# Replacing the per-engine hardware loop of the four-stage tile pipeline with full unrolling, and dropping the helper tensor and copies that served the loop

A Trainium2 kernel in raw Bass, reviewed for correctness before it was run.

## The reference

~~~python
import numpy as np
import jax
import jax.numpy as jnp
def _softmax(x, axis=-1):
    return jax.nn.softmax(x, axis=axis)
def _gelu(x):
    return jax.nn.gelu(x, approximate=True)
def _silu(x):
    return jax.nn.silu(x)
def _sigmoid(x):
    return jax.nn.sigmoid(x)
def _layernorm(x, axis=-1, eps=1e-05):
    m = jnp.mean(x, axis=axis, keepdims=True)
    v = jnp.var(x, axis=axis, keepdims=True)
    return (x - m) / jnp.sqrt(v + eps)
def _scatter_add(tgt, idx, src, axis=0):
    return tgt.at[idx].add(src)
def _segment_sum(src, seg, n):
    return jax.ops.segment_sum(src, seg, n)
kernel_name = 'mk_pixart_seq_d2_seqx_r4_fd9828'
def setup_inputs(seed: int=0):
    np.random.seed(seed)
    _w = jnp.asarray
    def _rec_inputs():
        import jax
        import jax.numpy as jnp
        _rk = jax.random.key(seed)
        x = 7.22e-05 + 1 * jax.random.normal(jax.random.fold_in(_rk, 1), (4, 1024, 256), jnp.float32)
        _lenS = 1024 - jax.random.randint(jax.random.fold_in(_rk, 7), (4,), 0, max(1, 1024 // 4) + 1, jnp.int32)
        _lenS2 = 77 - jax.random.randint(jax.random.fold_in(_rk, 8), (4,), 0, max(1, 77 // 4) + 1, jnp.int32)
        cond_1024 = 0.000887014 + 1.03683 * jax.random.normal(jax.random.fold_in(_rk, 11), (4, 256), jnp.float32)
        _ctx_1024P = jax.random.normal(jax.random.fold_in(_rk, 12), (4, 16, 256), jnp.float32)
        _ctx_1024c = jax.random.dirichlet(jax.random.fold_in(_rk, 512), 0.3 * jnp.ones((16,), jnp.float32), (4, 77))
        _ctx_1024t = jnp.einsum('bsk,bkd->bsd', _ctx_1024c, _ctx_1024P)
        _ctx_1024t = _ctx_1024t * jax.lax.rsqrt(jnp.mean(jnp.square(_ctx_1024t)) + 1e-12) * 0.953939
        ctx_1024 = 0.00086875 + 0.999764 * (_ctx_1024t + 0.3 * jax.random.normal(jax.random.fold_in(_rk, 612), (4, 77, 256), jnp.float32))
        return (x, cond_1024, ctx_1024)
    x, cond_1024, ctx_1024 = _rec_inputs()
    def _L0_xcond_setup():
        import jax, jax.numpy as jnp
        import numpy as np
        C = 256
        H = 16
        D = C // H
        WIN = 128
        SHIFT = 64
        TOPK = 16
        HID = 1024
        EPS = 1e-06
        def _ln(x):
            x32 = x.astype(jnp.float32)
            m = x32.mean(-1, keepdims=True)
            v = jnp.mean((x32 - m) ** 2, axis=-1, keepdims=True)
            return ((x32 - m) * jax.lax.rsqrt(v + EPS)).astype(x.dtype)
        def _self_attn(h, w_qkv, b_qkv, w_so, b_so):
            B, L, _ = h.shape
            qkv = h @ w_qkv + b_qkv
            qkv = jnp.roll(qkv, -SHIFT, axis=1)
            nw = L // WIN
            qkv = qkv.reshape(B, nw, WIN, 3, H, D)
            q, k, v = (qkv[:, :, :, 0], qkv[:, :, :, 1], qkv[:, :, :, 2])
            scores = jnp.einsum('bnqhd,bnkhd->bnhqk', q, k) / jnp.sqrt(jnp.float32(D)).astype(h.dtype)
            attn = jax.nn.softmax(scores, axis=-1)
            o = jnp.einsum('bnhqk,bnkhd->bnqhd', attn, v).reshape(B, L, C)
            o = jnp.roll(o, SHIFT, axis=1)
            return o @ w_so + b_so
        def _topk_cross_attn(h, ctx, w_q, b_q, w_kv, b_kv, w_co, b_co):
            B, L, _ = h.shape
            Lc = ctx.shape[1]
            q = (h @ w_q + b_q).reshape(B, L, H, D)
            kv = (ctx @ w_kv + b_kv).reshape(B, Lc, 2, H, D)
            k, v = (kv[:, :, 0], kv[:, :, 1])
            scores = jnp.einsum('bqhd,bkhd->bhqk', q, k) / jnp.sqrt(jnp.float32(D)).astype(h.dtype)
            top_s, top_i = jax.lax.top_k(scores, TOPK)
            attn = jax.nn.softmax(top_s, axis=-1)
            v_bh = jnp.transpose(v, (0, 2, 1, 3))
            vg = jnp.take_along_axis(v_bh[:, :, None, :, :], top_i[..., None], axis=3)
            o = jnp.einsum('bhqk,bhqkd->bqhd', attn, vg).reshape(B, L, C)
            return o @ w_co + b_co
        def _swiglu(h, w_m1, b_m1, w_m2, b_m2):
            u = h @ w_m1 + b_m1
            a, b = (u[..., :HID], u[..., HID:])
            return jax.nn.silu(a) * b @ w_m2 + b_m2
        key = jax.random.key(seed)
        ks = jax.random.split(key, 24)
        s = 0.02
        inp = {'x': jax.random.normal(ks[0], (2, 1024, C), jnp.float32), 'mod': jax.random.normal(ks[1], (2, C), jnp.float32), 'context': jax.random.normal(ks[2], (2, 256, C), jnp.float32), 'w_ada': jax.random.normal(ks[3], (C, 9 * C), jnp.float32) * s, 'b_ada': jnp.zeros((9 * C,), jnp.float32), 'w_qkv': jax.random.normal(ks[4], (C, 3 * C), jnp.float32) * s, 'b_qkv': jnp.zeros((3 * C,), jnp.float32), 'w_so': jax.random.normal(ks[5], (C, C), jnp.float32) * s, 'b_so': jnp.zeros((C,), jnp.float32), 'w_q': jax.random.normal(ks[6], (C, C), jnp.float32) * s, 'b_q': jnp.zeros((C,), jnp.float32), 'w_kv': jax.random.normal(ks[7], (C, 2 * C), jnp.float32) * s, 'b_kv': jnp.zeros((2 * C,), jnp.float32), 'w_co': jax.random.normal(ks[8], (C, C), jnp.float32) * s, 'b_co': jnp.zeros((C,), jnp.float32), 'w_m1': jax.random.normal(ks[9], (C, 2 * HID), jnp.float32) * s, 'b_m1': jnp.zeros((2 * HID,), jnp.float32), 'w_m2': jax.random.normal(ks[10], (HID, C), jnp.float32) * s, 'b_m2': jnp.zeros((C,), jnp.float32)}
        return inp
    _L0_xcond_all = _L0_xcond_setup()
    _L0_xcond_in = {k: v for k, v in _L0_xcond_all.items() if k in ('w_ada', 'b_ada', 'w_qkv', 'b_qkv', 'w_so', 'b_so', 'w_q', 'b_q', 'w_kv', 'b_kv', 'w_co', 'b_co', 'w_m1', 'b_m1', 'w_m2', 'b_m2')}
    del _L0_xcond_all
    def _L1_xcond_setup():
        import jax, jax.numpy as jnp
        import numpy as np
        EPS = 1e-05
        def _ada_ln(x, c, W_ss, b_ss):
            mu = jnp.mean(x, axis=-1, keepdims=True)
            var = jnp.mean((x - mu) ** 2, axis=-1, keepdims=True)
            h = (x - mu) / jnp.sqrt(var + EPS)
            ss = jax.nn.silu(c) @ W_ss + b_ss
            scale, bias = jnp.split(ss, 2, axis=-1)
            return (1.0 + scale)[:, None, :] * h + bias[:, None, :]
        key = jax.random.key(seed)
        ks = jax.random.split(key, 12)
        B, Lq, Lkv, H = (8, 512, 128, 256)
        s = 0.02
        return {'x_q': jax.random.normal(ks[0], (B, Lq, H), jnp.float32), 'x_kv': jax.random.normal(ks[1], (B, Lkv, H), jnp.float32), 't_vec': jax.random.normal(ks[2], (B, H), jnp.float32), 'Wq': jax.random.normal(ks[3], (H, H), jnp.float32) * s, 'bq': jnp.zeros((H,), jnp.float32), 'Wkv': jax.random.normal(ks[4], (H, 2 * H), jnp.float32) * s, 'bkv': jnp.zeros((2 * H,), jnp.float32), 'Wp': jax.random.normal(ks[5], (H, H), jnp.float32) * s, 'bp': jnp.zeros((H,), jnp.float32), 'Wss_q': jax.random.normal(ks[6], (H, 2 * H), jnp.float32) * s, 'bss_q': jnp.zeros((2 * H,), jnp.float32), 'Wss_kv': jax.random.normal(ks[7], (H, 2 * H), jnp.float32) * s, 'bss_kv': jnp.zeros((2 * H,), jnp.float32)}
    _L1_xcond_all = _L1_xcond_setup()
    _L1_xcond_in = {k: v for k, v in _L1_xcond_all.items() if k in ('Wq', 'bq', 'Wkv', 'bkv', 'Wp', 'bp', 'Wss_q', 'bss_q', 'Wss_kv', 'bss_kv')}
    del _L1_xcond_all
    return {'x': x, 'cond_1024': cond_1024, 'ctx_1024': ctx_1024, 'L0_xcond_w_ada': _L0_xcond_in['w_ada'], 'L0_xcond_b_ada': _L0_xcond_in['b_ada'], 'L0_xcond_w_qkv': _L0_xcond_in['w_qkv'], 'L0_xcond_b_qkv': _L0_xcond_in['b_qkv'], 'L0_xcond_w_so': _L0_xcond_in['w_so'], 'L0_xcond_b_so': _L0_xcond_in['b_so'], 'L0_xcond_w_q': _L0_xcond_in['w_q'], 'L0_xcond_b_q': _L0_xcond_in['b_q'], 'L0_xcond_w_kv': _L0_xcond_in['w_kv'], 'L0_xcond_b_kv': _L0_xcond_in['b_kv'], 'L0_xcond_w_co': _L0_xcond_in['w_co'], 'L0_xcond_b_co': _L0_xcond_in['b_co'], 'L0_xcond_w_m1': _L0_xcond_in['w_m1'], 'L0_xcond_b_m1': _L0_xcond_in['b_m1'], 'L0_xcond_w_m2': _L0_xcond_in['w_m2'], 'L0_xcond_b_m2': _L0_xcond_in['b_m2'], 'L1_xcond_Wq': _L1_xcond_in['Wq'], 'L1_xcond_bq': _L1_xcond_in['bq'], 'L1_xcond_Wkv': _L1_xcond_in['Wkv'], 'L1_xcond_bkv': _L1_xcond_in['bkv'], 'L1_xcond_Wp': _L1_xcond_in['Wp'], 'L1_xcond_bp': _L1_xcond_in['bp'], 'L1_xcond_Wss_q': _L1_xcond_in['Wss_q'], 'L1_xcond_bss_q': _L1_xcond_in['bss_q'], 'L1_xcond_Wss_kv': _L1_xcond_in['Wss_kv'], 'L1_xcond_bss_kv': _L1_xcond_in['bss_kv']}
def reference(x, cond_1024, ctx_1024, L0_xcond_w_ada, L0_xcond_b_ada, L0_xcond_w_qkv, L0_xcond_b_qkv, L0_xcond_w_so, L0_xcond_b_so, L0_xcond_w_q, L0_xcond_b_q, L0_xcond_w_kv, L0_xcond_b_kv, L0_xcond_w_co, L0_xcond_b_co, L0_xcond_w_m1, L0_xcond_b_m1, L0_xcond_w_m2, L0_xcond_b_m2, L1_xcond_Wq, L1_xcond_bq, L1_xcond_Wkv, L1_xcond_bkv, L1_xcond_Wp, L1_xcond_bp, L1_xcond_Wss_q, L1_xcond_bss_q, L1_xcond_Wss_kv, L1_xcond_bss_kv):
    import jax
    import jax.numpy as jnp
    def _L0_xcond_ref(x, mod, context, w_ada, b_ada, w_qkv, b_qkv, w_so, b_so, w_q, b_q, w_kv, b_kv, w_co, b_co, w_m1, b_m1, w_m2, b_m2):
        import jax, jax.numpy as jnp
        import numpy as np
        C = 256
        H = 16
        D = C // H
        WIN = 128
        SHIFT = 64
        TOPK = 16
        HID = 1024
        EPS = 1e-06
        def _ln(x):
            x32 = x.astype(jnp.float32)
            m = x32.mean(-1, keepdims=True)
            v = jnp.mean((x32 - m) ** 2, axis=-1, keepdims=True)
            return ((x32 - m) * jax.lax.rsqrt(v + EPS)).astype(x.dtype)
        def _self_attn(h, w_qkv, b_qkv, w_so, b_so):
            B, L, _ = h.shape
            qkv = h @ w_qkv + b_qkv
            qkv = jnp.roll(qkv, -SHIFT, axis=1)
            nw = L // WIN
            qkv = qkv.reshape(B, nw, WIN, 3, H, D)
            q, k, v = (qkv[:, :, :, 0], qkv[:, :, :, 1], qkv[:, :, :, 2])
            scores = jnp.einsum('bnqhd,bnkhd->bnhqk', q, k) / jnp.sqrt(jnp.float32(D)).astype(h.dtype)
            attn = jax.nn.softmax(scores, axis=-1)
            o = jnp.einsum('bnhqk,bnkhd->bnqhd', attn, v).reshape(B, L, C)
            o = jnp.roll(o, SHIFT, axis=1)
            return o @ w_so + b_so
        def _topk_cross_attn(h, ctx, w_q, b_q, w_kv, b_kv, w_co, b_co):
            B, L, _ = h.shape
            Lc = ctx.shape[1]
            q = (h @ w_q + b_q).reshape(B, L, H, D)
            kv = (ctx @ w_kv + b_kv).reshape(B, Lc, 2, H, D)
            k, v = (kv[:, :, 0], kv[:, :, 1])
            scores = jnp.einsum('bqhd,bkhd->bhqk', q, k) / jnp.sqrt(jnp.float32(D)).astype(h.dtype)
            top_s, top_i = jax.lax.top_k(scores, TOPK)
            attn = jax.nn.softmax(top_s, axis=-1)
            v_bh = jnp.transpose(v, (0, 2, 1, 3))
            vg = jnp.take_along_axis(v_bh[:, :, None, :, :], top_i[..., None], axis=3)
            o = jnp.einsum('bhqk,bhqkd->bqhd', attn, vg).reshape(B, L, C)
            return o @ w_co + b_co
        def _swiglu(h, w_m1, b_m1, w_m2, b_m2):
            u = h @ w_m1 + b_m1
            a, b = (u[..., :HID], u[..., HID:])
            return jax.nn.silu(a) * b @ w_m2 + b_m2
        m = jax.nn.silu(mod) @ w_ada + b_ada
        sh_msa, sc_msa, g_msa, sh_mca, sc_mca, g_mca, sh_mlp, sc_mlp, g_mlp = [m[:, i * C:(i + 1) * C][:, None, :] for i in range(9)]
        h = _ln(x) * (1 + sc_msa) + sh_msa
        h = _self_attn(h, w_qkv, b_qkv, w_so, b_so)
        x = x + h * g_msa
        h = _ln(x) * (1 + sc_mca) + sh_mca
        h = _topk_cross_attn(h, context, w_q, b_q, w_kv, b_kv, w_co, b_co)
        x = x + h * g_mca
        h = _ln(x) * (1 + sc_mlp) + sh_mlp
        h = _swiglu(h, w_m1, b_m1, w_m2, b_m2)
        x = x + h * g_mlp
        return x
    def _L1_xcond_ref(x_q, x_kv, t_vec, Wq, bq, Wkv, bkv, Wp, bp, Wss_q, bss_q, Wss_kv, bss_kv):
        import jax, jax.numpy as jnp
        import numpy as np
        EPS = 1e-05
        def _ada_ln(x, c, W_ss, b_ss):
            mu = jnp.mean(x, axis=-1, keepdims=True)
            var = jnp.mean((x - mu) ** 2, axis=-1, keepdims=True)
            h = (x - mu) / jnp.sqrt(var + EPS)
            ss = jax.nn.silu(c) @ W_ss + b_ss
            scale, bias = jnp.split(ss, 2, axis=-1)
            return (1.0 + scale)[:, None, :] * h + bias[:, None, :]
        B, Lq, H = x_q.shape
        Lkv = x_kv.shape[1]
        nh = 16
        dh = H // nh
        xq = _ada_ln(x_q, t_vec, Wss_q, bss_q)
        xkv = _ada_ln(x_kv, t_vec, Wss_kv, bss_kv)
        q = (xq @ Wq + bq).reshape(B, Lq, nh, dh)
        kv = (xkv @ Wkv + bkv).reshape(B, Lkv, 2, nh, dh)
        k = kv[:, :, 0]
        v = kv[:, :, 1]
        scores = jnp.einsum('bqhd,bkhd->bhqk', q, k) / jnp.sqrt(jnp.float32(dh))
        attn = jax.nn.softmax(scores, axis=-1)
        out = jnp.einsum('bhqk,bkhd->bqhd', attn, v).reshape(B, Lq, H)
        return x_q + (out @ Wp + bp)
    x = _L0_xcond_ref(x, cond_1024, ctx_1024, L0_xcond_w_ada, L0_xcond_b_ada, L0_xcond_w_qkv, L0_xcond_b_qkv, L0_xcond_w_so, L0_xcond_b_so, L0_xcond_w_q, L0_xcond_b_q, L0_xcond_w_kv, L0_xcond_b_kv, L0_xcond_w_co, L0_xcond_b_co, L0_xcond_w_m1, L0_xcond_b_m1, L0_xcond_w_m2, L0_xcond_b_m2)
    x = _L1_xcond_ref(x, ctx_1024, cond_1024, L1_xcond_Wq, L1_xcond_bq, L1_xcond_Wkv, L1_xcond_bkv, L1_xcond_Wp, L1_xcond_bp, L1_xcond_Wss_q, L1_xcond_bss_q, L1_xcond_Wss_kv, L1_xcond_bss_kv)
    return x
_drawn_inputs = setup_inputs
def setup_inputs(seed=0):
    import zlib
    import numpy as np
    out = dict(_drawn_inputs(seed))
    spreads = {'L0_xcond_b_ada': (0.0, 0.397),
     'L0_xcond_b_qkv': (0.0, 0.8),
     'L0_xcond_b_so': (0.0, 0.375),
     'L0_xcond_b_q': (0.0, 0.8),
     'L0_xcond_b_kv': (0.0, 0.8),
     'L0_xcond_b_co': (0.0, 0.396),
     'L0_xcond_b_m1': (0.0, 0.8),
     'L0_xcond_b_m2': (0.0, 1.426),
     'L1_xcond_bq': (0.0, 2.0),
     'L1_xcond_bkv': (0.0, 0.8),
     'L1_xcond_bp': (0.0, 0.638),
     'L1_xcond_bss_q': (0.0, 2.0),
     'L1_xcond_bss_kv': (0.0, 2.0)}
    factors = {'L0_xcond_w_qkv': 8.0,
     'L0_xcond_w_so': 6.101,
     'L0_xcond_w_q': 7.343,
     'L0_xcond_w_kv': 3.878,
     'L0_xcond_w_co': 3.486,
     'L0_xcond_w_m1': 6.127,
     'L0_xcond_w_m2': 6.11,
     'L1_xcond_Wq': 54.179,
     'L1_xcond_Wss_q': 61.553,
     'L1_xcond_Wkv': 3.826,
     'L1_xcond_Wp': 3.792,
     'L1_xcond_Wss_kv': 8.0}
    for name, (base, spread) in spreads.items():
        noise = np.random.default_rng([zlib.crc32(name.encode()), seed]).standard_normal(out[name].shape)
        drawn = base * np.exp(spread * noise) if base else spread * noise
        out[name] = jnp.asarray(drawn.astype(out[name].dtype))
    for name, factor in factors.items():
        out[name] = (out[name] * factor).astype(out[name].dtype)
    return out
~~~

## The kernel before

This version passed the check below.

Parts that the change does not touch are left out, as marked.

~~~python
from contextlib import ExitStack
import numpy as np
import concourse.bass as bass
from concourse import mybir
F32 = mybir.dt.float32
ALU = mybir.AluOpType
ACT = mybir.ActivationFunctionType
AX = mybir.AxisListType
BATCH, LEN, CH, HEADS, LC = 4, 1024, 256, 16, 77
P = 128
HD = CH // HEADS
KC = CH // P
HH = HEADS // KC
TPB = LEN // P
TILES = BATCH * TPB
SHIFT, TOPK, HID = 64, 16, 1024
HJ = HID // P
PAIRS = HEADS * LC
NCH = -(-PAIRS // P)
TAIL = PAIRS - (NCH - 1) * P
V1 = HD + 1
H0 = [P * c // LC for c in range(NCH)]
NH = [min(P * c + P - 1, PAIRS - 1) // LC - H0[c] + 1 for c in range(NCH)]
NHM = max(NH)
SCALE = 1.0 / float(HD) ** 0.5
LOW = -3.0e38
EPS0, EPS1 = 1e-6, 1e-5
COLS = [("mod_scale", 10), ("mod_shift", 10), ("bq_a", 2), ("bk_a", 2), ("bv_a", 2), ("bq_b", 2), ("bk_b", 2),
        ("bv_b", 2), ("bq_d", 2), ("bk_d", 2), ("bv_d", 2), ("bm1_a", HJ), ("bm1_b", HJ)]
COL = {}
for _name, _n in COLS:
    COL[_name] = sum(n for k, n in COLS[:len(COL)])
NCOLS = sum(n for _, n in COLS)
def block_kernel(nc, a, out):
    ctx = ExitStack()
    with ctx:
        def sb(name, shape, dt=F32, stack=ctx):
            return stack.enter_context(nc.sbuf_tensor(name, shape, dt))
        def sem(name):
            return ctx.enter_context(nc.semaphore(name))
        ps = ctx.enter_context(nc.psum_tensor("ps", [P, 8, 512], F32))
        PS = {s: ps[:, 2 * n:2 * n + 2, :] for n, s in enumerate("ABCD")}
        scratch = {s: nc.dram_tensor(f"v_flat_{s}", [BATCH, HEADS, LC, HD], F32, kind="Internal").ap() for s in "BD"}
        w_qkv = sb("w_qkv_sb", [P, KC, 3 * CH])
        w_so = sb("w_so_sb", [P, KC, CH])
        w_q = sb("w_q_sb", [P, KC, CH])
        w_co = sb("w_co_sb", [P, KC, CH])
        w_m1 = sb("w_m1_sb", [P, KC, 2 * HID])
        w_m2 = sb("w_m2_sb", [P, HJ, CH])
        w_qd = sb("w_qd_sb", [P, KC, CH])
        w_pd = sb("w_pd_sb", [P, KC, CH])
        cols = sb("cols_sb", [P, NCOLS])
        ident = sb("ident_sb", [P, P])
        mask4 = sb("mask4_sb", [P, 4])
        scaleT = sb("scaleT", [P, 10, BATCH])
        shiftT = sb("shiftT", [P, 10, BATCH])
        gate = sb("gate", [P, 3, BATCH, CH])
        gate_b = sb("gate_b", [P, 3, BATCH, CH])
        bp_row = sb("bp_row", [P, CH])
        kT = {s: sb(f"kT_{s}", [P, KC, BATCH, LC]) for s in "BD"}
        vblk = {s: sb(f"vblk_{s}", [P, BATCH, NCH, NHM * V1]) for s in "BD"}
        half_neg = sb("half_neg", [P, BATCH])
        eps = sb("eps", [P, 2])
        carrier = sb("carrier", [P, 1 + 4 + 4 * KC])
        X, XN, XG, HT, TMP, ST, MV, VE, RS = ({} for _ in range(9))
        def work(s):
            X[s] = sb(f"x_{s}", [P, CH])
            XN[s] = sb(f"xn_{s}", [P, CH])
            XG[s] = sb(f"xg_{s}", [P, CH])
            HT[s] = sb(f"hT_{s}", [P, KC, P])
            TMP[s] = sb(f"tmp_{s}", [P, CH])
            ST[s] = sb(f"st_{s}", [P, 6])
            MV[s] = sb(f"mv_{s}", [P, 2])
            VE[s] = sb(f"ve_{s}", [P, 1])
            RS[s] = sb(f"rstd_{s}", [P, 1])
        QT, KB, PR, PT, O, OT, MX, RC = ({} for _ in range(8))
        def attention_work(s, pairs):
            QT[s] = sb(f"qT_{s}", [P, KC, P])
            KB[s] = sb(f"kblk_{s}", [P, KC, 4, pairs])
            O[s] = sb(f"o_{s}", [P, HEADS, HD])
            OT[s] = sb(f"oT_{s}", [P, KC, P])
            MX[s] = sb(f"mx_{s}", [P, HEADS, 8])
            RC[s] = sb(f"rc_{s}", [P, HEADS, 1])
            if pairs == P:
                PR[s] = sb(f"p_{s}", [P, HEADS, P])
                PT[s] = sb(f"pT_{s}", [P, HEADS, P])
# ... lines 87 to 92 left out
        va = sb("v_A", [P, HEADS, V1])
        with ExitStack() as early:
            w_mod = sb("w_mod_sb", [P, KC, 20 * P], F32, early)
            w_gate = sb("w_gate_sb", [P, KC, 3 * CH], F32, early)
# ... lines 97 to 118 left out
        S = sb("scores_B", [P, HEADS, LC])
        R = sb("scores_left_B", [P, HEADS, LC])
        MX2 = sb("mx2_B", [P, HEADS, 8])
        work("C")
        SA = sb("silu_C", [P, HJ, P])
        G = sb("hidden_C", [P, HJ, P])
        work("D")
        attention_work("D", LC)
        Y = sb("y_D", [P, CH])
# ... lines 128 to 130 left out
        mod_ps, mod_done, gate_ps, gate_done, gb_done = (sem(n) for n in (
            "mod_ps", "mod_done", "gate_ps", "gate_done", "gb_done"))
        zeroed, pad_ok = sem("zeroed"), {s: sem(f"pad_ok_{s}") for s in "BD"}
        cstat, crstd, cnorm, ct_ps, kv_hT = (sem(n) for n in ("cstat", "crstd", "cnorm", "ct_ps", "kv_hT"))
        ck_ps, ck_done, cv_ps, cv_done, v_out, v_in, vb_done = (
            {s: sem(f"{n}_{s}") for s in "BD"} for n in ("ck_ps", "ck_done", "cv_ps", "cv_done", "v_out", "v_in", "vb_done"))
        pool_self, dve_self = sem("pool_self"), sem("dve_self")
        def per_stage(name, stages="ABCD"):
            return {s: sem(f"{name}_{s}") for s in stages}
        x_in = per_stage("x_in")
        stats = per_stage("stats")
        rstd = per_stage("rstd")
        xn_ok = per_stage("xn_ok")
# ... lines 144 to 149 left out
        s_ps = per_stage("s_ps", "ABD")
        s_rd = per_stage("s_rd", "ABD")
        mx_ok = per_stage("mx_ok", "AD")
        p_ok = per_stage("p_ok", "ABD")
# ... lines 154 to 156 left out
        rc_ok = per_stage("rc_ok", "ABD")
        o_ok = per_stage("o_ok", "ABD")
        ot_ps = per_stage("ot_ps", "ABD")
        ot_ok = per_stage("ot_ok", "ABD")
        y_ps = per_stage("y_ps")
        tmp_ok = per_stage("tmp_ok")
        top_ok = [sem(f"top_ok_{c}") for c in range(KC)]
        sm_ok = sem("sm_ok")
        e_ok = sem("e_ok")
        u_ps, sa_ok, g_ok = sem("u_ps"), sem("sa_ok"), sem("g_ok")
        y_out = sem("y_out")
        NEXT = {"A": "B", "B": "C", "C": "D"}
        LN = {"A": 0, "B": 1, "C": 2, "D": 3}
        EPS = {"A": EPS0, "B": EPS0, "C": EPS0, "D": EPS1}
        BQ = {"A": "bq_a", "B": "bq_b", "D": "bq_d"}
        BV = {"A": "bv_a", "B": "bv_b", "D": "bv_d"}
        GATE = {0: "C", 1: "B", 2: "C"}
        CV = {"B": "B", "D": "C"}
        WO = {"A": w_so, "B": w_co, "D": w_pd}
        def col(name, n=0):
            return cols[:, COL[name] + n:COL[name] + n + 1]
        def pick(view, t):
            b = t // TPB
            return view[:, b, :] if isinstance(b, int) else view[:, bass.ds(b, 1), :].rearrange("p b n -> p (b n)")
        def mod_col(table, idx, t):
            return pick(table[:, idx, :].rearrange("p (b n) -> p b n", n=1), t)
        DEPTH = 4
        def iterate(engine, body):
            for i in range(DEPTH + 1):
                body(i)
            with engine.Fori(DEPTH + 1, TILES) as i:
                body(i)
            for i in range(TILES, TILES + DEPTH):
                body(i)
        def run(step, s, i, lag, *more):
            t = i - lag
            if not isinstance(t, int) or 0 <= t < TILES:
                step(s, t, *more)
        def settle(dve, semaphore, value, slot):
            dve.wait_ge(semaphore, value)
            if not isinstance(value, int):
                nc.vector.tensor_copy(carrier[:, 1 + slot:2 + slot], carrier[:, 0:1])
        def starts(i, lag):
            return isinstance(i, int) and i == lag
        def first(t):
            return isinstance(t, int) and t == 0
        def pairs_view(ap, c):
            return ap[:, c * HH * LC:(c + 1) * HH * LC].rearrange("p (h k) -> p h k", h=HH)
        def score_banks(s, c=None):
            return PS[s][:, :, 0:4 * LC]
        block = ctx.enter_context(nc.Block())
        @block.sync
        def _(sp):
            def load_weights(dst, src, s):
                sp.dma_start(dst, src).then_inc(ld[s], 16)
            x_blocks = a["x"].rearrange("b (u p) c -> (b u) p c", p=SHIFT)
            out_blocks = out.rearrange("b (u p) c -> (b u) p c", p=SHIFT)
            PER = LEN // SHIFT
            def halves(t):
                second = (t // TPB) * PER + (2 * t + 2) % PER
                return 2 * t + 1, second
            def block_of(view, u):
                return view[u] if isinstance(u, int) else view[bass.ds(u, 1)].rearrange("a p c -> (a p) c")
            def load_x(t):
                if not first(t):
                    sp.wait_ge(xn_ok["A"], t)
                    sp.wait_ge(xg_ok["A"], t)
                for n, u in enumerate(halves(t)):
                    sp.dma_start(X["A"][n * SHIFT:(n + 1) * SHIFT, :], block_of(x_blocks, u)).then_inc(x_in["A"], 16)
            def store_y(t):
                sp.wait_ge(tmp_ok["D"], t + 1)
                for n, u in enumerate(halves(t)):
                    sp.dma_start(block_of(out_blocks, u), Y[n * SHIFT:(n + 1) * SHIFT, :]).then_inc(y_out, 16)
            load_weights(condT[:], a["condT"], "cond")
            load_weights(ident[:], a["ident"], "small")
            load_x(0)
            load_weights(w_mod[:, :, 0:4 * P], a["w_mod"][:, :, 0:4 * P], "mod_a")
            load_weights(cols[:], a["cols"], "small")
            load_weights(mask4[:], a["mask4"], "small")
            load_weights(w_qkv[:], a["w_qkv"], "qkv")
            for k in range(KC):
                load_weights(w_mod[:, k, 4 * P:20 * P], a["w_mod"][:, k, 4 * P:20 * P], "mod")
            load_weights(w_gate[:], a["w_gate"], "gate")
            load_weights(vmask[:], a["vmask"], "ctx")
            load_weights(ctxn[:], a["ctxn"], "ctx")
            load_weights(ctxT[:], a["ctxT"], "ctx")
            load_weights(rows[:], a["rows"][:, 0:6, :].partition_broadcast(P).rearrange("p a n c -> p (a n) c"), "rows")
            load_weights(w_kv["B"][:], a["w_kv"], "kv_b")
            load_weights(w_so[:], a["w_so"], "so")
            load_weights(w_kv["D"][:], a["Wkv"], "kv_d")
            load_weights(w_q[:], a["w_q"], "b")
            load_weights(w_co[:], a["w_co"], "b")
            load_weights(w_m1[:], a["w_m1"], "c")
            load_weights(w_m2[:], a["w_m2"], "c")
            load_weights(w_qd[:], a["Wq"], "d")
            load_weights(w_pd[:], a["Wp"], "d")
            load_weights(bp_row[:], a["rows"][:, 6, :].partition_broadcast(P).rearrange("p a c -> p (a c)"), "bp")
            def set_up_flat(s):
                sp.wait_ge(cv_done[s], 1)
                for b in range(BATCH):
                    sp.dma_start(scratch[s][b].rearrange("h k d -> k h d"),
                                 vn[s][:, b, :].rearrange("k (h d) -> k h d", h=HEADS)).then_inc(v_out[s], 16)
                sp.wait_ge(v_out[s], 16 * BATCH)
                sp.wait_ge(zeroed, 7)
                full = (NCH - 1) * P
                for b in range(BATCH):
                    flat = scratch[s][b].rearrange("h k d -> (h k) d")
                    sp.dma_start(vf[s][:, b, 0:NCH - 1, 0:HD],
                                 flat[0:full].rearrange("(c p) d -> p c d", p=P)).then_inc(v_in[s], 16)
                    sp.dma_start(vf[s][0:TAIL, b, NCH - 1, 0:HD], flat[full:PAIRS]).then_inc(v_in[s], 16)
            def load(s, t):
                if not first(t):
                    load_x(t)
            def store(s, t):
                store_y(t)
            def body(i):
                run(load, "A", i, 0)
                if isinstance(i, int) and i == 1:
                    set_up_flat("B")
                    set_up_flat("D")
                run(store, "D", i, 4)
            iterate(sp, body)
            sp.wait_ge(y_out, 32 * TILES)
        @block.gpsimd
        def _(pool):
            g = nc.gpsimd
            selfs = [0]
            def link(ins):
                selfs[0] += 1
                ins.then_inc(pool_self, 1)
                pool.wait_ge(pool_self, selfs[0])
            g.memset(half_neg[:], -0.5).then_inc(zeroed, 1)
            g.memset(va[:, :, HD:V1], 1.0).then_inc(zeroed, 1)
            for s in "BD":
                link(g.memset(vf[s][:], 0.0))
                g.memset(vf[s][:, :, :, HD:V1], 1.0).then_inc(zeroed, 1)
            g.memset(carrier[:], 0.0).then_inc(zeroed, 1)
            g.memset(eps[:, 0:1], EPS0).then_inc(zeroed, 1)
            g.memset(eps[:, 1:2], EPS1).then_inc(zeroed, 1)
            pool.wait_ge(zeroed, 7)
            def set_up_gates():
                pool.wait_ge(ld["rows"], 16)
                for n in range(3):
                    pool.wait_ge(gate_done, n + 1)
                    g.tensor_tensor(gate_b[:, n], gate[:, n], rows[:, 3 + n:4 + n, :].to_broadcast([P, BATCH, CH]),
                                    ALU.mult).then_inc(gb_done, 1)
                pool.wait_ge(gb_done, 3)
                g.memset(PR["B"][:, PAIRS:NCH * P], 0.0).then_inc(pad_ok["B"], 1)
            def set_up_context_rstd():
                pool.wait_ge(cstat, 2 * BATCH)
                link(g.tensor_scalar(cve[:], cmv[:, :, 1], EPS1, None, ALU.add))
                g.tensor_tensor(crs[:], cve[:], half_neg[0:LC, :], ALU.pow).then_inc(crstd, 1)
            def set_up_values(s):
                pool.wait_ge(v_in[s], 32 * BATCH)
                pool.wait_ge(ld["ctx"], 16 * 3)
                for b in range(BATCH):
                    ins = g.tensor_tensor(vblk[s][:, b].rearrange("p c (n v) -> p c n v", n=NHM),
                                          vf[s][:, b].unsqueeze(2).to_broadcast([P, NCH, NHM, V1]),
                                          vmask[:].unsqueeze(3).to_broadcast([P, NCH, NHM, V1]), ALU.mult)
                ins.then_inc(vb_done[s], 1)
                if s == "D":
                    g.memset(PR[s][:, PAIRS:NCH * P], 0.0).then_inc(pad_ok[s], 1)
            def reciprocal_root(s, t):
                pool.wait_ge(stats[s], 2 * t + 2)
                g.tensor_tensor(VE[s][:], MV[s][:, 1:2], eps[:, LN[s] // 3:LN[s] // 3 + 1], ALU.add).then_inc(rstd[s], 1)
                pool.wait_ge(rstd[s], 2 * t + 1)
                g.tensor_tensor(RS[s][:], VE[s][:], half_neg[:, 0:1], ALU.pow).then_inc(rstd[s], 1)
            def gated_bias(s, t):
                if s == "A":
                    pool.wait_ge(x_in[s], 32 * t + 32)
                if s != "D" and not first(t):
                    pool.wait_ge(x_in[NEXT[s]], t)
                if s == "D":
                    if not first(t):
                        pool.wait_ge(tmp_ok["D"], t)
                    else:
                        pool.wait_ge(ld["bp"], 16)
                    bias = bp_row[:]
                    pool.wait_ge(x_in[s], t + 1)
                else:
                    bias = pick(gate_b[:, LN[s]], t)
                    if s != "A":
                        pool.wait_ge(x_in[s], t + 1)
                g.tensor_tensor(XG[s][:], X[s][:], bias, ALU.add).then_inc(xg_ok[s], 1)
            def key_blocks(s, t):
                if first(t):
                    pool.wait_ge(ld["small"], 16 * 3)
                if s == "A":
                    pool.wait_ge(q_ok[s], t + 1)
                else:
                    pool.wait_ge(ck_done[s], 1)
                    if not first(t):
                        pool.wait_ge(s_ps[s], 2 * t)
                for c in range(KC):
                    if s == "A":
# ... lines 352 to 359 left out
            def less_max(s, t, c):
                pool.wait_ge(top_ok[c], 4 * t + 1)
                g.tensor_tensor(pairs_view(PR["B"], c), S[:, c * HH:(c + 1) * HH, :],
                                MX["B"][:, c * HH:(c + 1) * HH, 0:1].to_broadcast([P, HH, LC]),
                                ALU.subtract).then_inc(sm_ok, 1)
            def residual(s, t):
                pool.wait_ge(tmp_ok[s], t + 1)
                nxt = NEXT[s]
                pool.wait_ge(xg_ok[s], t + 1)
                if not first(t):
                    pool.wait_ge(xn_ok[nxt], t)
                    pool.wait_ge(xg_ok[nxt], t)
                g.tensor_tensor(X[nxt][:], XG[s][:], TMP[s][:], ALU.add).then_inc(x_in[nxt], 1)
            def body(i):
                run(key_blocks, "B", i, 3)
                run(reciprocal_root, "A", i, 2)
                run(less_max, "B", i, 3, 0)
                if starts(i, 3):
                    set_up_values("B")
                run(gated_bias, "B", i, 3)
                run(less_max, "B", i, 3, 1)
                run(gated_bias, "C", i, 4)
                if starts(i, 4):
                    set_up_values("D")
                run(key_blocks, "A", i, 2)
                if starts(i, 2):
                    set_up_context_rstd()
                    set_up_gates()
                run(gated_bias, "A", i, 2)
                run(key_blocks, "D", i, 4)
                run(residual, "C", i, 4)
                run(reciprocal_root, "D", i, 4)
                run(residual, "B", i, 3)
                run(reciprocal_root, "C", i, 3)
                run(residual, "A", i, 2)
                run(reciprocal_root, "B", i, 2)
                run(gated_bias, "D", i, 4)
            iterate(pool, body)
        @block.scalar
        def _(act):
            sc = nc.scalar
            def set_up_keys(s):
                act.wait_ge(ck_ps[s], 1)
                for c in range(KC):
                    ins = sc.activation(kT[s][:, c].rearrange("p b k -> p (b k)"), PS["D"][:, c, 0:BATCH * LC],
                                        ACT.Identity, bias=col(f"bk_{s.lower()}", c))
                ins.then_inc(ck_done[s], 1)
            def set_up_values(s):
                act.wait_ge(cv_ps[s], 1)
                sc.copy(vn[s][:].rearrange("k (m n) c -> k m (n c)", m=2), PS[CV[s]][0:LC]).then_inc(cv_done[s], 1)
            def set_up_context():
                act.wait_ge(ct_ps, 1)
                act.wait_ge(mod_done, 5)
                for c in range(KC):
                    for b in range(BATCH):
                        ins = sc.activation(kvT[:, c, b, :], PS["C"][:, c, b * LC:(b + 1) * LC], ACT.Identity,
                                            scale=scaleT[:, 8 + c, b:b + 1], bias=shiftT[:, 8 + c, b:b + 1])
                ins.then_inc(kv_hT, 1)
            def modulate(s, t):
                act.wait_ge(h_ps[s], t + 1)
                if first(t):
                    act.wait_ge(mod_done, LN[s] + 1)
                for c in range(KC):
                    ins = sc.activation(HT[s][:, c, :], PS[s][:, 1, c * P:(c + 1) * P], ACT.Identity,
                                        scale=mod_col(scaleT, 2 * LN[s] + c, t), bias=mod_col(shiftT, 2 * LN[s] + c, t))
                ins.then_inc(h_ok[s], 1)
            def queries(s, t):
                act.wait_ge(q_ps[s], t + 1)
                for c in range(KC):
                    ins = sc.activation(QT[s][:, c, :], PS[s][:, 0, c * P:(c + 1) * P], ACT.Identity, bias=col(BQ[s], c))
# ... lines 430 to 435 left out
            def exponentials(s, t, c):
                if s == "A":
                    act.wait_ge(s_rd[s], 2 * t + c + 1)
                    w = PR[s][:, c * HH:(c + 1) * HH, :]
                    sc.activation(w, w, ACT.Exp, scale=SCALE).then_inc(p_ok[s], 1)
                elif s == "B":
                    act.wait_ge(sm_ok, 2 * t + c + 1)
                    w = pairs_view(PR[s], c)
                    sc.activation(w, w, ACT.Exp, scale=SCALE).then_inc(e_ok, 1)
                else:
                    act.wait_ge(s_rd[s], 2 * t + c + 1)
                    w = pairs_view(PR[s], c)
                    sc.activation(w, w, ACT.Exp, scale=SCALE).then_inc(p_ok[s], 1)
            def copy_scores(s, t, c):
                act.wait_ge(s_ps["B"], 2 * t + c + 1)
                sc.copy(S[:, c * HH:(c + 1) * HH, :].rearrange("p (j h) k -> p j (h k)", j=2),
                        score_banks("B")).then_inc(s_rd["B"], 1)
            def weights_out(s, t, c):
                act.wait_ge(pt_ps[s], 2 * t + c + 1)
                if s == "A":
                    ins = sc.copy(PT[s][:, c * HH:(c + 1) * HH, :].rearrange("p (j h) q -> p j (h q)", j=2), PS[s])
# ... lines 457 to 462 left out
            def output_t(s, t):
                act.wait_ge(ot_ps[s], t + 1)
                for c in range(KC):
                    ins = sc.activation(OT[s][:, c, :], PS[s][:, 1, c * P:(c + 1) * P], ACT.Identity, bias=col(BV[s], c))
                ins.then_inc(ot_ok[s], 1)
            def silu(s, t, j):
                act.wait_ge(u_ps, HJ * t + j + 1)
                sc.activation(SA[:, j, :], PS["C"][:, j % 2, 0:P], ACT.Silu, bias=col("bm1_a", j)).then_inc(sa_ok, 1)
            def body(i):
                run(weights_out, "A", i, 1, 1)
                if starts(i, 1):
# ... lines 474 to 494 left out
                    set_up_keys("D")
                run(modulate, "A", i, 0)
                run(silu, "C", i, 2, 4)
                run(copy_scores, "B", i, 1, 1)
                if starts(i, 1):
                    set_up_values("D")
                run(silu, "C", i, 2, 5)
                run(queries, "A", i, 0)
                run(silu, "C", i, 2, 6)
                run(silu, "C", i, 2, 7)
                run(exponentials, "B", i, 1, 0)
                run(exponentials, "B", i, 1, 1)
                run(exponentials, "A", i, 0, 0)
                run(weights_out, "B", i, 1, 0)
                run(output_t, "D", i, 3)
                run(weights_out, "B", i, 1, 1)
                run(exponentials, "A", i, 0, 1)
                run(weights_out, "A", i, 0, 0)
                run(modulate, "D", i, 2)
            act.wait_ge(ld["cond"], 16)
            sc.activation(scT[:], condT[:], ACT.Silu).then_inc(silu_done, 1)
            act.wait_ge(ld["small"], 16 * 3)
            iterate(act, body)
        @block.vector
        def _(dve):
            v = nc.vector
            def set_up_condition():
                dve.wait_ge(silu_done, 1)
                for c in range(KC):
                    ins = v.tensor_copy(screp[:, c], scT[:, c, :].unsqueeze(2).to_broadcast([P, BATCH, P]))
                ins.then_inc(rep_done, 1)
            def set_up_context_statistics():
                dve.wait_ge(ld["ctx"], 16 * 3)
                for b in range(BATCH):
                    v.bn_stats(cst[:, b, :], ctxn[:, b, :]).then_inc(cstat, 1)
                dve.wait_ge(cstat, BATCH)
                for b in range(BATCH):
                    v.bn_aggr(cmv[:, b, :], cst[:, b, :]).then_inc(cstat, 1)
            def set_up_context():
                dve.wait_ge(crstd, 1)
                for b in range(BATCH):
                    ins = v.tensor_scalar(cn[:, b, :], ctxn[:, b, :], cmv[:, b, 0:1], crs[:, b:b + 1],
                                          ALU.subtract, ALU.mult)
                ins.then_inc(cnorm, 1)
            def set_up_modulation(ln):
                dve.wait_ge(mod_ps, ln + 1)
                if ln == 0:
                    dve.wait_ge(ld["small"], 16 * 3)
                mod = PS["D"][:, ln % 2, 0:16].rearrange("p (m i b) -> p m i b", m=2, b=BATCH)
                for m, (table, name) in enumerate(((scaleT, "mod_scale"), (shiftT, "mod_shift"))):
                    ins = v.scalar_tensor_tensor(
                        out=table[:, 2 * ln:2 * ln + 2, :], in0=mod[:, m], scalar=1.0 - m,
                        in1=cols[:, COL[name] + 2 * ln:COL[name] + 2 * ln + 2].unsqueeze(2).to_broadcast([P, KC, BATCH]),
                        op0=ALU.add, op1=ALU.add)
                ins.then_inc(mod_done, 1)
            def set_up_gate(n):
                dve.wait_ge(gate_ps, n + 1)
                if n == 0:
                    dve.wait_ge(ld["rows"], 16)
                v.tensor_tensor(gate[:, n].rearrange("p (m b) c -> p m b c", m=2),
                                PS[GATE[n]].rearrange("p m (b c) -> p m b c", b=2),
                                rows[:, n:n + 1, :].unsqueeze(1).to_broadcast([P, 2, 2, CH]), ALU.add).then_inc(gate_done, 1)
            def statistics(s, t):
                dve.wait_ge(x_in[s], 32 * t + 32 if s == "A" else t + 1)
                v.bn_stats(ST[s][:], X[s][:]).then_inc(stats[s], 1)
                if not first(t):
                    dve.wait_ge(xn_ok[s], t)
                settle(dve, stats[s], 2 * t + 1, LN[s])
                v.bn_aggr(MV[s][:], ST[s][:]).then_inc(stats[s], 1)
            def normalise(s, t):
                dve.wait_ge(rstd[s], 2 * t + 2)
                if not first(t):
                    dve.wait_ge(h_ps[s], t)
                v.tensor_scalar(XN[s][:], X[s][:], MV[s][:, 0:1], RS[s][:], ALU.subtract, ALU.mult).then_inc(xn_ok[s], 1)
            def maxima(s, t, c):
                dve.wait_ge(s_ps[s], 2 * t + c + 1)
                view = (PS[s].rearrange("p j (h k) -> p j h k", h=4) if s == "A"
                        else score_banks(s).rearrange("p j (h k) -> p j h k", h=4))
                v.tensor_reduce(MX[s][:, c * HH:(c + 1) * HH, 0].rearrange("p (j h) -> p j h", j=2), view,
                                AX.X, ALU.max).then_inc(mx_ok[s], 1)
                dve.wait_ge(mx_ok[s], 2 * t + c + 1)
                w = PR[s][:, c * HH:(c + 1) * HH, :] if s == "A" else pairs_view(PR[s], c)
                n = P if s == "A" else LC
                v.tensor_tensor(w.rearrange("p (j h) k -> p j h k", j=2), view,
                                MX[s][:, c * HH:(c + 1) * HH, 0:1].rearrange("p (j h) o -> p j h o", j=2)
                                .to_broadcast([P, 2, 4, n]), ALU.subtract).then_inc(s_rd[s], 1)
            def select(s, t, c, step):
                if step == 0:
                    settle(dve, s_rd["B"], 2 * t + c + 1, 4 + 4 * c)
                else:
                    settle(dve, top_ok[c], 4 * t + step, 4 + 4 * c + step)
                for h in range(c * HH, (c + 1) * HH):
                    if step == 0:
                        ins = v.max(MX["B"][:, h, :], S[:, h, :])
                    elif step == 1:
                        ins = v.match_replace(R[:, h, :], MX["B"][:, h, :], S[:, h, :], LOW)
                    elif step == 2:
                        ins = v.max(MX2[:, h, :], R[:, h, :])
                    else:
                        ins = v.match_replace(R[:, h, :], MX2[:, h, :], R[:, h, :], LOW)
                ins.then_inc(top_ok[c], 1)
            def keep_chosen(s, t, c):
                dve.wait_ge(top_ok[c], 4 * t + 4)
                dve.wait_ge(e_ok, 2 * t + c + 1)
                w = PR["B"][:, c * HH * LC:(c + 1) * HH * LC]
                v.scalar_tensor_tensor(out=w, in0=R[:, c * HH:(c + 1) * HH, :].rearrange("p h k -> p (h k)"), scalar=LOW,
                                       in1=w, op0=ALU.is_equal, op1=ALU.mult).then_inc(p_ok["B"], 1)
            def normalise_output(s, t):
                dve.wait_ge(pv_ps[s], t + 1)
                acc = PS[s][:, 0, 0:HEADS * V1].rearrange("p (h v) -> p h v", h=HEADS)
                v.reciprocal(RC[s][:], acc[:, :, HD:V1]).then_inc(rc_ok[s], 1)
                dve.wait_ge(rc_ok[s], t + 1)
                v.tensor_tensor(O[s][:], acc[:, :, 0:HD], RC[s][:].to_broadcast([P, HEADS, HD]),
                                ALU.mult).then_inc(o_ok[s], 1)
            def gated(s, t):
                dve.wait_ge(y_ps[s], t + 1)
                y = PS[s][:, 0, 0:CH]
                if s == "D":
                    dve.wait_ge(xg_ok[s], t + 1)
                    if not first(t):
                        dve.wait_ge(y_out, 32 * t)
                    v.tensor_tensor(Y[:], y, XG[s][:], ALU.add).then_inc(tmp_ok[s], 1)
                    return
                if first(t):
                    dve.wait_ge(gate_done, LN[s] + 1)
                else:
                    dve.wait_ge(x_in[NEXT[s]], t)
                v.tensor_tensor(TMP[s][:], y, pick(gate[:, LN[s]], t), ALU.mult).then_inc(tmp_ok[s], 1)
            def hidden(s, t, j):
                dve.wait_ge(sa_ok, HJ * t + j + 1)
                v.scalar_tensor_tensor(out=G[:, j, :], in0=PS["C"][:, j % 2, P:2 * P], scalar=col("bm1_b", j),
                                       in1=SA[:, j, :], op0=ALU.add, op1=ALU.mult).then_inc(g_ok, 1)
            def body(i):
                run(maxima, "A", i, 1, 1)
                if starts(i, 1):
# ... lines 630 to 657 left out
                run(hidden, "C", i, 2, 3)
                run(select, "B", i, 1, 0, 0)
                run(select, "B", i, 1, 0, 1)
                run(hidden, "C", i, 2, 4)
                run(select, "B", i, 1, 1, 0)
                run(select, "B", i, 1, 0, 2)
                run(hidden, "C", i, 2, 5)
                run(select, "B", i, 1, 1, 1)
                run(hidden, "C", i, 2, 6)
                run(select, "B", i, 1, 0, 3)
                run(hidden, "C", i, 2, 7)
                run(select, "B", i, 1, 1, 2)
                run(keep_chosen, "B", i, 1, 0)
                run(maxima, "A", i, 0, 0)
                if starts(i, 0):
                    set_up_context_statistics()
                    set_up_modulation(3)
                    set_up_gate(0)
                run(select, "B", i, 1, 1, 3)
                run(normalise_output, "D", i, 3)
                run(keep_chosen, "B", i, 1, 1)
                run(gated, "C", i, 2)
            dve.wait_ge(zeroed, 7)
            iterate(dve, body)
        @block.tensor
        def _(pe):
            mm = nc.tensor.matmul
            def set_up_modulation(ln):
                if ln == 0:
                    pe.wait_ge(silu_done, 1)
                    pe.wait_ge(ld["mod_a"], 16)
                elif ln == 1:
                    pe.wait_ge(ld["mod"], 32)
                if ln >= 2:
                    pe.wait_ge(mod_done, ln - 1)
                for i in range(4 * ln, 4 * ln + 4):
                    for c in range(KC):
                        ins = mm(PS["D"][:, ln % 2, i % 4 * BATCH:(i % 4 + 1) * BATCH], w_mod[:, c, i * P:(i + 1) * P], scT[:, c, :],
                                 start=(c == 0), stop=(c == KC - 1))
                ins.then_inc(mod_ps, 1)
            def set_up_gate(n):
                if n == 0:
                    pe.wait_ge(rep_done, 1)
                    pe.wait_ge(ld["gate"], 16)
                if n == 2:
                    pe.wait_ge(gate_done, 1)
# ... lines 704 to 772 left out
            def scores(s, t, c):
# ... lines 774 to 776 left out
                else:
                    pe.wait_ge(s_rd[s], 2 * t + 1)
                n = 4 * (P if s == "A" else LC)
                for j in range(2):
# ... lines 781 to 784 left out
            def transpose_p(s, t, c):
                if c == 0:
                    pe.wait_ge(s_rd[s], 2 * t + 2)
                    if s != "A" and first(t):
                        pe.wait_ge(pad_ok[s], 1)
                else:
# ... lines 791 to 802 left out
            def weigh_values(s, t, part, parts):
# ... lines 804 to 808 left out
                else:
                    if first(t) and part == 0:
                        pe.wait_ge(vb_done[s], 1)
                    for n in range(part * NCH // parts, (part + 1) * NCH // parts):
# ... lines 813 to 823 left out
            def project_o(s, t):
                pe.wait_ge(ot_ok[s], t + 1)
                if first(t) and s == "A":
                    pe.wait_ge(ld["so"], 16)
                for k in range(KC):
# ... lines 829 to 845 left out
            def down(s, t, half):
# ... lines 847 to 850 left out
                if half == 1:
                    ins.then_inc(y_ps["C"], 1)
            def body(i):
                run(transpose_h, "A", i, 0)
                if starts(i, 0):
# ... lines 856 to 897 left out
                run(weigh_values, "A", i, 0, 2, 4)
                run(weigh_values, "A", i, 0, 3, 4)
                if starts(i, 0):
                    set_up_context()
                run(scores, "D", i, 2, 1)
                run(transpose_o, "A", i, 0)
                run(transpose_h, "C", i, 1)
                run(project_o, "A", i, 0)
                if starts(i, 0):
                    set_up_values("B")
                run(transpose_p, "D", i, 2, 0)
                run(up, "C", i, 1, 0)
                run(up, "C", i, 1, 1)
                run(transpose_p, "D", i, 2, 1)
                run(transpose_h, "B", i, 0)
                run(up, "C", i, 1, 2)
                run(project_q, "B", i, 0)
                run(up, "C", i, 1, 3)
                run(scores, "B", i, 0, 0)
                if starts(i, 0):
                    set_up_keys("D")
                run(up, "C", i, 1, 4)
            iterate(pe, body)
def _chunks(w):
    return np.ascontiguousarray(w.reshape(-1, P, w.shape[-1]).transpose(1, 0, 2))
def _laid_out(i):
    n = {k: np.asarray(v) for k, v in i.items()}
    L0 = {k[9:]: v for k, v in n.items() if k.startswith("L0_xcond_")}
    L1 = {k[9:]: v for k, v in n.items() if k.startswith("L1_xcond_")}
    parts = lambda v, k: np.split(v, k, axis=-1)
    ada, bada = parts(L0["w_ada"], 9), parts(L0["b_ada"], 9)
    wq, bq = parts(L1["Wss_q"], 2), parts(L1["bss_q"], 2)
    wk, bk = parts(L1["Wss_kv"], 2), parts(L1["bss_kv"], 2)
    bqkv, bkv0, bkv1, bm1 = parts(L0["b_qkv"], 3), parts(L0["b_kv"], 2), parts(L1["bkv"], 2), parts(L0["b_m1"], 2)
    flat = np.concatenate([bada[1], bada[4], bada[7], bq[0], bk[0], bada[0], bada[3], bada[6], bq[1], bk[1],
                           bqkv[0], bqkv[1], bqkv[2], L0["b_q"], bkv0[0], bkv0[1], L1["bq"], bkv1[0], bkv1[1],
                           bm1[0], bm1[1]])
    pair = np.arange(NCH)[None, :, None] * P + np.arange(P)[:, None, None]
    head = np.array(H0)[None, :, None] + np.arange(NHM)[None, None, :]
    return {
        "x": n["x"],
        "condT": np.ascontiguousarray(n["cond_1024"].T.reshape(KC, P, BATCH).transpose(1, 0, 2)),
        "ctxT": np.ascontiguousarray(n["ctx_1024"].transpose(2, 0, 1).reshape(KC, P, BATCH, LC).transpose(1, 0, 2, 3)),
        "ctxn": np.ascontiguousarray(n["ctx_1024"].transpose(1, 0, 2)),
        "cols": np.ascontiguousarray(flat.reshape(-1, P).T),
# ... lines 943 to 952 left out
def kernel(**inputs):
# ... lines 954 to 957 left out
    for name, arr in _laid_out(inputs).items():
        arrays[f"in_{name}"] = arr
        aps[name] = nc.dram_tensor(f"in_{name}", arr.shape, mybir.dt.from_np(arr.dtype), kind="ExternalInput").ap()
    out = nc.dram_tensor("out_0", (BATCH, LEN, CH), F32, kind="ExternalOutput").ap()
    block_kernel(nc, aps, out)
    r = run_bass_kernel_spmd(nc, [arrays], core_ids=[0])
    return r.results[0]["out_0"]
~~~

## The change

The kernel runs 32 tiles through four stages A to D, with each engine walking the same skewed schedule. The rewrite unrolls all 36 trips in Python, so every tile index, semaphore target and address is a build-time constant. The tiny Vector copies into `carrier`, which ran only when a wait value was held in a register, are then unnecessary. The tensor, its memset and its share of the `zeroed` count go with them.

~~~diff
--- before.py
+++ after.py
@@ -60,9 +60,8 @@
         kT = {s: sb(f"kT_{s}", [P, KC, BATCH, LC]) for s in "BD"}
         vblk = {s: sb(f"vblk_{s}", [P, BATCH, NCH, NHM * V1]) for s in "BD"}
         half_neg = sb("half_neg", [P, BATCH])
         eps = sb("eps", [P, 2])
-        carrier = sb("carrier", [P, 1 + 4 + 4 * KC])
         X, XN, XG, HT, TMP, ST, MV, VE, RS = ({} for _ in range(9))
         def work(s):
             X[s] = sb(f"x_{s}", [P, CH])
             XN[s] = sb(f"xn_{s}", [P, CH])
@@ -175,32 +174,22 @@
         WO = {"A": w_so, "B": w_co, "D": w_pd}
         def col(name, n=0):
             return cols[:, COL[name] + n:COL[name] + n + 1]
         def pick(view, t):
-            b = t // TPB
-            return view[:, b, :] if isinstance(b, int) else view[:, bass.ds(b, 1), :].rearrange("p b n -> p (b n)")
+            return view[:, t // TPB, :]
         def mod_col(table, idx, t):
             return pick(table[:, idx, :].rearrange("p (b n) -> p b n", n=1), t)
         DEPTH = 4
-        def iterate(engine, body):
-            for i in range(DEPTH + 1):
-                body(i)
-            with engine.Fori(DEPTH + 1, TILES) as i:
-                body(i)
-            for i in range(TILES, TILES + DEPTH):
+        def iterate(body):
+            for i in range(TILES + DEPTH):
                 body(i)
         def run(step, s, i, lag, *more):
-            t = i - lag
-            if not isinstance(t, int) or 0 <= t < TILES:
-                step(s, t, *more)
-        def settle(dve, semaphore, value, slot):
-            dve.wait_ge(semaphore, value)
-            if not isinstance(value, int):
-                nc.vector.tensor_copy(carrier[:, 1 + slot:2 + slot], carrier[:, 0:1])
+            if 0 <= i - lag < TILES:
+                step(s, i - lag, *more)
         def starts(i, lag):
-            return isinstance(i, int) and i == lag
+            return i == lag
         def first(t):
-            return isinstance(t, int) and t == 0
+            return t == 0
         def pairs_view(ap, c):
             return ap[:, c * HH * LC:(c + 1) * HH * LC].rearrange("p (h k) -> p h k", h=HH)
         def score_banks(s, c=None):
             return PS[s][:, :, 0:4 * LC]
@@ -215,9 +204,9 @@
             def halves(t):
                 second = (t // TPB) * PER + (2 * t + 2) % PER
                 return 2 * t + 1, second
             def block_of(view, u):
-                return view[u] if isinstance(u, int) else view[bass.ds(u, 1)].rearrange("a p c -> (a p) c")
+                return view[u]
             def load_x(t):
                 if not first(t):
                     sp.wait_ge(xn_ok["A"], t)
                     sp.wait_ge(xg_ok["A"], t)
@@ -256,9 +245,9 @@
                 for b in range(BATCH):
                     sp.dma_start(scratch[s][b].rearrange("h k d -> k h d"),
                                  vn[s][:, b, :].rearrange("k (h d) -> k h d", h=HEADS)).then_inc(v_out[s], 16)
                 sp.wait_ge(v_out[s], 16 * BATCH)
-                sp.wait_ge(zeroed, 7)
+                sp.wait_ge(zeroed, 6)
                 full = (NCH - 1) * P
                 for b in range(BATCH):
                     flat = scratch[s][b].rearrange("h k d -> (h k) d")
                     sp.dma_start(vf[s][:, b, 0:NCH - 1, 0:HD],
@@ -270,13 +259,13 @@
             def store(s, t):
                 store_y(t)
             def body(i):
                 run(load, "A", i, 0)
-                if isinstance(i, int) and i == 1:
+                if starts(i, 1):
                     set_up_flat("B")
                     set_up_flat("D")
                 run(store, "D", i, 4)
-            iterate(sp, body)
+            iterate(body)
             sp.wait_ge(y_out, 32 * TILES)
         @block.gpsimd
         def _(pool):
             g = nc.gpsimd
@@ -289,12 +278,11 @@
             g.memset(va[:, :, HD:V1], 1.0).then_inc(zeroed, 1)
             for s in "BD":
                 link(g.memset(vf[s][:], 0.0))
                 g.memset(vf[s][:, :, :, HD:V1], 1.0).then_inc(zeroed, 1)
-            g.memset(carrier[:], 0.0).then_inc(zeroed, 1)
             g.memset(eps[:, 0:1], EPS0).then_inc(zeroed, 1)
             g.memset(eps[:, 1:2], EPS1).then_inc(zeroed, 1)
-            pool.wait_ge(zeroed, 7)
+            pool.wait_ge(zeroed, 6)
             def set_up_gates():
                 pool.wait_ge(ld["rows"], 16)
                 for n in range(3):
                     pool.wait_ge(gate_done, n + 1)
@@ -393,9 +381,9 @@
                 run(reciprocal_root, "C", i, 3)
                 run(residual, "A", i, 2)
                 run(reciprocal_root, "B", i, 2)
                 run(gated_bias, "D", i, 4)
-            iterate(pool, body)
+            iterate(body)
         @block.scalar
         def _(act):
             sc = nc.scalar
             def set_up_keys(s):
@@ -513,9 +501,9 @@
                 run(modulate, "D", i, 2)
             act.wait_ge(ld["cond"], 16)
             sc.activation(scT[:], condT[:], ACT.Silu).then_inc(silu_done, 1)
             act.wait_ge(ld["small"], 16 * 3)
-            iterate(act, body)
+            iterate(body)
         @block.vector
         def _(dve):
             v = nc.vector
             def set_up_condition():
@@ -558,9 +546,9 @@
                 dve.wait_ge(x_in[s], 32 * t + 32 if s == "A" else t + 1)
                 v.bn_stats(ST[s][:], X[s][:]).then_inc(stats[s], 1)
                 if not first(t):
                     dve.wait_ge(xn_ok[s], t)
-                settle(dve, stats[s], 2 * t + 1, LN[s])
+                dve.wait_ge(stats[s], 2 * t + 1)
                 v.bn_aggr(MV[s][:], ST[s][:]).then_inc(stats[s], 1)
             def normalise(s, t):
                 dve.wait_ge(rstd[s], 2 * t + 2)
                 if not first(t):
@@ -579,11 +567,11 @@
                                 MX[s][:, c * HH:(c + 1) * HH, 0:1].rearrange("p (j h) o -> p j h o", j=2)
                                 .to_broadcast([P, 2, 4, n]), ALU.subtract).then_inc(s_rd[s], 1)
             def select(s, t, c, step):
                 if step == 0:
-                    settle(dve, s_rd["B"], 2 * t + c + 1, 4 + 4 * c)
-                else:
-                    settle(dve, top_ok[c], 4 * t + step, 4 + 4 * c + step)
+                    dve.wait_ge(s_rd["B"], 2 * t + c + 1)
+                else:
+                    dve.wait_ge(top_ok[c], 4 * t + step)
                 for h in range(c * HH, (c + 1) * HH):
                     if step == 0:
                         ins = v.max(MX["B"][:, h, :], S[:, h, :])
                     elif step == 1:
@@ -676,10 +664,10 @@
                 run(select, "B", i, 1, 1, 3)
                 run(normalise_output, "D", i, 3)
                 run(keep_chosen, "B", i, 1, 1)
                 run(gated, "C", i, 2)
-            dve.wait_ge(zeroed, 7)
-            iterate(dve, body)
+            dve.wait_ge(zeroed, 6)
+            iterate(body)
         @block.tensor
         def _(pe):
             mm = nc.tensor.matmul
             def set_up_modulation(ln):
@@ -916,9 +904,9 @@
                 run(scores, "B", i, 0, 0)
                 if starts(i, 0):
                     set_up_keys("D")
                 run(up, "C", i, 1, 4)
-            iterate(pe, body)
+            iterate(body)
 def _chunks(w):
     return np.ascontiguousarray(w.reshape(-1, P, w.shape[-1]).transpose(1, 0, 2))
 def _laid_out(i):
     n = {k: np.asarray(v) for k, v in i.items()}
~~~

## The check

The check is the build for the chip, then a run in the instruction-level simulator with its race detector on. The run must end, and the outputs must be finite and agree with the reference within bounds. The ways it can end:

A. it passes
B. a data race: two accesses to the same memory (SBUF, PSUM or DRAM) that nothing orders, a PSUM bank conflict among them
C. a semaphore race: a wait that different increments can meet, or an increment or clear that is not ordered with a wait and can change what the wait sees
D. deadlock or hang: instructions wait on each other for ever, whether the build finds the cycle, the simulator stops, or the run times out
E. NaN or inf turns up in an output or on the way
F. wrong values: finite, but they differ from the reference by more than the check allows
G. a read of memory that was never written or still holds another tile's data, or an access out of bounds
H. the build refuses the kernel: no space, an operand or instruction that the hardware rules do not allow, or a check of the builder such as low-precision accumulation
I. the chip stops the program with an error

## The review, before the run

**Trip coverage.** The old `iterate` ran 5 static trips (0..4), `Fori(5, 32)` for 27 trips, then 4 static trips (32..35), which is 36 in all. The new one runs `range(TILES + DEPTH)`, also 0..35. In the old loop the guard in `run` let every step through. With i in 5..31 and lags 0..4, t lies in 1..31, so the new `0 <= i - lag < TILES` is true for the same steps. Each engine therefore issues the same sequence as before, minus the carrier copies. All five call sites (`sp`, `pool`, `act`, `dve`, `pe`) use the new one-argument form.

**Set-up hooks.** `starts(i, lag)` fired only on integer i. The visible lags are 0 to 4, all in the old static prologue, so each hook still fires exactly once. `first(t)` is true only at t = 0, as before.

**`zeroed` count.** Increments are now `half_neg` 1, `va` 1, the `vf` ones columns for B and D 2, and `eps` 2, a total of 6. The zero-fill of `vf` goes through `link`, which uses `pool_self`. The waits in `sp`, `pool` and `dve` all moved from 7 to 6. Each waits for the full total, so no subset of increments can meet it early. A forgotten 7 elsewhere would hang; none is visible, though some PE and ACT lines are not shown.

**Removed `settle`.** This deserves the least trust, because Vector program order alone does not make a read-after-write safe; the Trainium skill's "VectorE: DVE Perf Modes" says a semaphore is needed.
- `bn_stats` increments `stats[s]`, and `dve.wait_ge(stats[s], 2 * t + 1)` stands before `bn_aggr`. `stats` rises by two per tile, so after tile t-1 it is 2t, and 2t+1 can come only from this `bn_stats`.
- `select` waits on `top_ok[c]` at `4 * t + step`. Each (t, c) adds four, so step 1 needs 4t+1 and step 3 needs 4t+3. Only the last of eight head operations increments, which is sound for in-order completion on one engine.
- Step 0 waits on `s_rd["B"]` at `2 * t + c + 1`, raised by ACT's `copy_scores`.

The old `settle` emitted its copy only when the value was not an int. The static prologue and epilogue therefore already ran these waits without the copy and passed, including tiles with t > 0. Nothing read `carrier` except those copies.

**Buffer reuse across trips.**
- X["A"]: the reload waits `xn_ok["A"]` and `xg_ok["A"]` at t. `x_in["A"]` gains 32 per tile and consumers wait for 32t+32. Tile t+1's DMAs cannot start before tile t is consumed, so the two tiles' increments cannot mix.
- Y: `gated` for D waits `y_out` at 32t before overwriting, and `store_y` waits `tmp_ok["D"]` at t+1.
- X of the next stage: `residual` waits `xn_ok[nxt]` and `xg_ok[nxt]` at t.

None of these orderings came from the loop's branch.

**Indices.** `pick` now always takes `view[:, t // TPB, :]`, the old int branch; t // 8 runs 0..3. In `halves`, t = 7 gives blocks 15 and 0, t = 8 gives 17 and 18, and t = 31 gives 63 and 48. All lie within 64 blocks, and the roll wraps inside each batch.

**Memory layout.** Dropping `carrier` frees 13 floats per partition before the `early` region. The early tensors and the tensors that later reuse their space shift together, so their overlap stays the same. Space use only falls.

**Build.** Static code grows from ten body copies (nine static plus the loop) to 36, on the order of ten thousand instructions or more. Every instruction form already existed in the static trips, and large immediate waits such as `y_out` 1024 were already built. Numerics and PSUM use are unchanged.

**Remaining doubt.** An unseen line could still use `settle`, `carrier` or the old count, or build time could become a problem.

Chances: A 93%, B 2%, C 0.5%, D 2%, E 0.5%, F 0.5%, G 0.5%, H 1%, I 0%.
Forecast: A

## The result

The version passed the check. It also gave the right result on a Trainium2 chip.

## Why

The change keeps each engine's sequence of steps and, apart from the total of `zeroed`, its semaphore arithmetic. The copies it removes wrote values that no remaining step reads.

**Trips.** The old `iterate` covered trips 0 to 4, then 5 to 31 in `Fori`, then 32 to 35. `for i in range(TILES + DEPTH)` covers 0 to 35. For trips 5 to 31, any lag from 0 to 4 gives a tile between 1 and 31, so `0 <= i - lag < TILES` admits what the old guard let through unchecked. A slip to `range(TILES)` would have ended at trip 31, where `run(store, "D", i, 4)` reaches only tile 27. That is at most 28 stores of 32, or 896, and `sp.wait_ge(y_out, 32 * TILES)` needs 1024, so the kernel would have hung (not run).

**Hooks.** `starts` and `first` tested for an integer as well as for equality. The loop variable began at 5, so the hooks shown, with lags 0 to 4, already fired once each in static trips. They still do.

**The `zeroed` count.** The increments are now one for `half_neg`, one for `va`, two for the ones columns of `vf`, and two for `eps`, which makes six. The waits on SP, Pool and Vector all read 6. Had one stayed at 7, it could never have been met; on Pool and Vector it stands before the loop body, so the kernel would have hung (not run). A wait below the full total could have been met while some of the fills were unfinished.

**Vector read-after-write.** The call to `settle` did two things: it waited, and for a register-held value it also issued a copy into `carrier`. The change keeps the wait and drops only the copy.
- `bn_stats` writes `ST[s]` and increments `stats[s]`. `dve.wait_ge(stats[s], 2 * t + 1)` stands between it and `bn_aggr`. After tile t-1 the count is 2t, so only this tile's `bn_stats` can supply the next increment.
- In `select`, the last of the eight head operations increments `top_ok[c]`, and the next step waits for `4 * t + step`. The semaphore is separate for each `c`, so interleaving the two halves does not disturb the count.
- Step 0 waits on `s_rd["B"]`, which `copy_scores` on the Scalar engine raises.

Deleting the whole `settle` call would have removed the wait too. The Trainium skill's "VectorE: DVE Perf Modes" says the flush between Vector operations does not make a same-engine read-after-write safe, and that a semaphore does. In the old static trips these waits already ran without the copy, `select` on tile 1 at trip 2 for example, and that version passed.

**Reuse across trips.** `load_x` waits for `xn_ok["A"]` and `xg_ok["A"]`, so the two loads of the next tile cannot add to `x_in["A"]` before the present tile's 32 has been consumed. `Y` is guarded by `dve.wait_ge(y_out, 32 * t)` and by `tmp_ok["D"]`. These waits use absolute counts and do not rest on the loop's branch.

**Addresses.** `view[:, t // TPB, :]` gives batches 0 to 3. `halves` stays within the 64 blocks of 64 rows, and tile 31 takes blocks 63 and 48.

The evidence does not settle whether the copies were ever needed for register-held waits, since no run without them in the loop form is shown. It also does not give the build time or the speed of the unrolled form.

## On a chip

A simulator pass alone leaves open whether the Vector engine's same-engine dependences hold with the real pipeline's timing; the Trainium skill's "VectorE: DVE Perf Modes" reports stale reads measured on trn2 when no semaphore stands between producer and consumer. Here the code keeps that wait at each place where a copy was removed, and the reported run on a Trainium2 chip gave the right result. How that result holds over many runs is not shown.

## The review in hindsight

The forecast was right. The deciding step was the observation about `settle`: "The static prologue and epilogue therefore already ran these waits without the copy and passed, including tiles with t > 0." It turned the most suspicious deletion into a form that the passing version already contained. The recount of `zeroed` to six and the proof that the old and new guards admit the same steps closed two other ways to break the change, as far as the printed lines go.

One sentence was broader than its support: "Nothing read `carrier` except those copies" could be checked only in the printed lines. The review did list an unseen use of `carrier` as its remaining doubt, and the passing build bears the claim out.

## What to carry to other kernels

When a hardware loop is replaced by unrolling, compare the sequence of (step, tile) pairs each engine issues before and after, and check that every one-time hook still fires once. When a helper write is deleted together with its increment, recount that semaphore's total and check every wait on it. Where a helper bundled a wait with another instruction, make sure the wait survives, because Vector program order does not protect a read-after-write. Static trips that already ran in the passing version are evidence for the instruction forms and waits they contain; check separately whether any ordering between trips came from the loop itself.
